# A change to a kernel

A Trainium2 kernel in raw Bass. Each change is traced through the code before it is run; then its result is given, and at the end why.

## The inputs

From the reference program:

~~~python
kernel_name = 'mk_gnn_preln_d4_gnn_r16_4f8170'
~~~

The reference program's inputs, by name, type and shape:

~~~text
x: float32 [625, 512]
src: int32 [20000]
dst: int32 [20000]
edge_attr_4: float32 [20000, 4]
edge_attr_64: float32 [20000, 64]
edge_attr_8: float32 [20000, 8]
edge_type_8: int32 [20000]
edge_weight: float32 [20000]
L0_gnn_W: float32 [512, 1024]
L0_gnn_b: float32 [512]
L1_gnn_basis0: float32 [4, 512, 512]
L1_gnn_comp0: float32 [8, 4]
L1_gnn_bias0: float32 [512]
L1_gnn_loop0: float32 [512, 512]
L1_gnn_basis1: float32 [4, 512, 512]
L1_gnn_comp1: float32 [8, 4]
L1_gnn_bias1: float32 [512]
L1_gnn_loop1: float32 [512, 512]
L2_gnn_W_up0: float32 [128, 128]
L2_gnn_W_up1: float32 [128, 128]
L2_gnn_W_mlp1: float32 [8, 64]
L2_gnn_W_mlp2: float32 [64, 64]
L2_gnn_W_mlp3: float32 [64, 64]
L2_gnn_W_mlp4: float32 [64, 512]
L2_gnn_W_out0: float32 [256, 128]
L2_gnn_W_out1: float32 [256, 128]
L3_gnn_W1: float32 [1088, 512]
L3_gnn_b1: float32 [512]
L3_gnn_W2: float32 [512, 512]
L3_gnn_b2: float32 [512]
L3_gnn_W3: float32 [1024, 512]
L3_gnn_b3: float32 [512]
L3_gnn_W4: float32 [512, 512]
L3_gnn_b4: float32 [512]
L3_gnn_gamma: float32 [512]
L3_gnn_beta: float32 [512]
~~~

## The kernel

This version passes the check below. Parts that the changes do not touch are left out, as marked.

~~~python
import numpy as np
import concourse.bass as bass
from concourse import mybir
from contextlib import ExitStack
FP32 = mybir.dt.float32
BF16 = mybir.dt.bfloat16
FP16 = mybir.dt.float16
I32 = mybir.dt.int32
U32 = mybir.dt.uint32
ALU = mybir.AluOpType
ACT = mybir.ActivationFunctionType
AX = mybir.AxisListType
P = 128
NODES, D, EDGES = 625, 512, 20000
NB, BN = 5, 125
EP = 125
EC = EDGES // EP
# ... lines 18 to 22 left out
NT = NG * TG
RECORD = 80
A64, A8, SMALL, SRC, DST = 0, 64, 72, 77, 78
Y, WEIGHT = 0, 4
RELS, BASES = 8, 4
MUL, HID = 128, 64
CELL = 16
BUCKETS = NB * (P // CELL)
PAIR = 2 * P
NI = (EDGES + NB * (PAIR - 1)) // PAIR + NB * (P // CELL - 1)
NI += (2 - NI) % 4
# ... lines 34 to 40 stand in the diff
NAMED = 0x3F80
SILU_2MOM = 1.679177
EPS = 1e-5
LIMIT = 20.0
# ... lines 45 to 47 left out
class Program:
    def __init__(self, nc, args, out):
        self.nc, self.inp, self.out = nc, args, out
        self.keep = ExitStack()
    def sb(self, name, shape, dt=FP32, ctx=None):
        return (ctx or self.keep).enter_context(self.nc.sbuf_tensor(name, shape, dt))
def constants(pg):
    nc = pg.nc
    pg.iota_free = pg.sb("iota_free", [P, P])
    pg.iota_src = pg.sb("iota_src", [P, PW], FP16)
    pg.iota_lane = pg.sb("iota_lane", [P, PT], BF16)
    pg.iota16 = pg.sb("iota16", [P, P], BF16)
    pg.lane_no = pg.sb("lane_no", [P, 1])
    pg.ident = pg.sb("ident", [P, P])
    pg.ones = pg.sb("ones", [P, P])
    pg.ident16 = pg.sb("ident16", [P, P], BF16)
    pg.before = pg.sb("before", [P, P])
    pg.ones16 = pg.sb("ones16", [P, 1], BF16)
    pg.ln2 = pg.sb("ln2", [P, 1])
    pg.log_bias = pg.sb("log_bias", [P, 1])
    pg.share_bias = pg.sb("share_bias", [P, 1])
    pg.record = pg.sb("slot_record", [P, NT, 4])
    pg.src_row = pg.sb("src_row", [P, NT], U32)
    pg.dst_in_block = pg.sb("dst_in_block", [P, NT])
    pg.block_of_tile = pg.sb("block_of_tile", [P, NT])
    pg.block_of_group = pg.sb("block_of_group", [1, NG], I32)
    pg.slot_row = pg.sb("slot_row", [EP, EC], U32)
    pg.x = pg.sb("x", [BN, NB, D])
    pg.x_stats = pg.sb("x_stats", [BN, NB, 6])
    pg.h_room = pg.sb("h", [P, NB, D])
    pg.h = pg.h_room[0:BN, :, :]
    pg.hT = pg.sb("hT", [P, D // P, NODES])
    pg.iota_twice = pg.hT[:, :, :].rearrange("p f n -> p (f n)")[:, PT:2 * PT].bitcast(BF16)\
        .rearrange("p (t j) -> p t j", j=2)
    pg.sorted = nc.dram_tensor("sorted_records", [NT * P, RECORD], FP32).ap()
    pg.pair_keep, pg.pair_once = ExitStack(), ExitStack()
    pg.pairs = pg.sb("pairs", [P, NB, COEFS + 1, PW], ctx=pg.pair_keep)
    pg.edge_record = pg.sb("edge_record", [P, LANDED, RECORD], ctx=pg.pair_keep)
    pg.last_ends = pg.sb("last_ends", [EP, EARLY - FIRST, 2], ctx=pg.pair_keep)
    pg.pair_src = pg.sb("pair_src", [P, PT], ctx=pg.pair_once)
    pg.pair_cell = pg.sb("pair_cell", [P, PT, CELL], BF16, pg.pair_once)
    pg.pair_high = pg.sb("pair_high", [P, PT, COEFS + 1], BF16, pg.pair_once)
    pg.pair_rest = pg.sb("pair_rest", [P, PT, COEFS], FP16, pg.pair_once)
    pg.pair_lane = pg.sb("pair_lane", [EP, EC], BF16, pg.pair_once)
    pg.pair_tile = pg.sb("pair_tile", [EP, EC], BF16, pg.pair_once)
    pg.key_part = pg.sb("key_part", [EP, 2, EC], FP16, pg.pair_once)
    pg.weight_part = pg.sb("weight_part", [EP, 3, EC], ctx=pg.pair_once)
    pg.weight_16 = pg.sb("edge_weight_16", [EP, 2, EC], BF16, pg.pair_once)
    pg.late_ends = pg.sb("late_ends", [EP, FIRST, 2], ctx=pg.pair_once)
    pg.column_of_item = pg.sb("column_of_item", [1, NI], I32, pg.pair_once)
    room = pg.pairs[:, :, :, :].rearrange("p s n d -> p (s n d)")
    late, rank, empty = (EC - EARLY) * RECORD, EC * BUCKETS, NT * RECORD // 5
    pg.late_record = room[0:EP, 0:late].rearrange("p (j r) -> p j r", r=RECORD)
    pg.bucket_rank = room[0:EP, late:late + rank].rearrange("p (b j) -> p b j", j=EC)
    pg.blank = room[:, late + rank:late + rank + empty]
    halves = room[0:EP, late + rank + empty:late + rank + empty + rank].bitcast(BF16)
    pg.first_in_row = halves[:, 0:rank].rearrange("p (b j) -> p b j", j=EC)
    pg.bucket_mine = halves[:, rank:2 * rank].rearrange("p (b j) -> p b j", j=EC)
    used = late + rank + empty + rank
    pg.bucket_slot = room[0:EP, used:used + rank].rearrange("p (b j) -> p b j", b=BUCKETS)
    pg.emptied = pg.keep.enter_context(nc.semaphore("emptied"))
    pg.x_in = pg.keep.enter_context(nc.semaphore("x_in"))
    pg.record_in = pg.keep.enter_context(nc.semaphore("late_record_in"))
    pg.scattered = pg.keep.enter_context(nc.semaphore("record_scattered"))
    pg.arrived = [pg.keep.enter_context(nc.semaphore(f"arrived{b}")) for b in range(RING * TG)]
    pg.landed = [0] * (RING * TG)
    with nc.semaphore("filled") as filled, nc.Block() as block:
        @block.gpsimd
        def _(pool):
            nc.gpsimd.iota(pg.iota_free[:, :], [[1, P]], base=0, channel_multiplier=0,
# ... lines 118 to 131 left out
            nc.gpsimd.memset(pg.ones[:, :], 1.0).then_inc(filled, 1)
# ... lines 133 to 137 left out
            nc.gpsimd.affine_select(out=pg.before[:, :], in_=pg.ones[:, :], compare_op=ALU.is_gt, fill=0.0,
                                    base=0, pattern=[[1, P]], channel_multiplier=-1)
def place_edges(pg):
    nc = pg.nc
    with ExitStack() as ctx:
        edge_values = pg.h_room[0:EP, :, :].rearrange("p b d -> p (b d)")[:, 0:14 * EC].rearrange("p (n j) -> p n j", j=EC)
        src, rel, dst, block_of, in_block, sub, low, weight, key1, slot, unit = (edge_values[:, n, :] for n in range(11))
        in_block_i, sub_i, low_i = (edge_values[:, n, :].bitcast(I32) for n in range(11, 14))
        ints = pg.sb("ints", [EP, 3, EC], I32, ctx)
        bucket = pg.sb("bucket", [EP, EC], BF16, ctx)
        bucket_no = pg.sb("bucket_no", [P, BUCKETS], BF16, ctx)
        keep, mine = pg.first_in_row, pg.bucket_mine
        rank, late, blank = pg.bucket_rank, pg.late_record, pg.blank
        weight_16 = pg.weight_16
        key_part_i = pg.sb("key_part_i", [EP, 3, EC], I32, ctx)
# ... lines 153 to 178 left out
        sem = {n: ctx.enter_context(nc.semaphore(n)) for n in
# ... lines 180 to 182 left out
        records = pg.inp["edge_floats"].rearrange("(p j) r -> p j r", j=EC)
        def over_buckets(x, buckets):
            return x.rearrange("p (a j) -> p a j", a=1).broadcast_to([EP, buckets, EC])
        def over_j(x):
            return x.rearrange("p (b a) -> p b a", a=1).broadcast_to([EP, x.shape[1], EC])
        @block.sync
        def _(sp):
            sp.dma_start(ints[:, 1, :], pg.inp["dst"].rearrange("(p j) -> p j", j=EC)).then_inc(sem["dst_in"], 16)
            for n, name in ((0, "src"), (2, "edge_type_8")):
                sp.dma_start(ints[:, n, :], pg.inp[name].rearrange("(p j) -> p j", j=EC)).then_inc(sem["ints_in"], 16)
            sp.dma_start(pg.edge_record[0:EP, 0:EARLY, :], records[:, 0:EARLY, :]).then_inc(sem["record_in"], 16)
            sp.dma_start(late[:, :, :], records[:, EARLY:EC, :]).then_inc(sem["record_in"], 16)
# ... lines 195 to 199 left out
            sp.dma_start(pg.x[:, :, :], pg.inp["x"].rearrange("(b p) d -> p b d", p=BN)).then_inc(pg.x_in, 16)
            sp.wait_ge(sem["ints_in"], 32)
        @block.gpsimd
        def _(pool):
# ... lines 204 to 219 left out
            nc.gpsimd.tensor_copy(pg.block_of_tile[:, :].rearrange("p (g k) -> p g k", k=TG),
                                  group_blk[:, :].rearrange("p (g a) -> p g a", a=1).broadcast_to([P, NG, TG]))
# ... lines 222 to 227 left out
        def _(act):
            def fill(to, value):
                parts, size = to.shape
                return nc.scalar.activation(to, pg.ones[0:parts, 0:1].broadcast_to([parts, size]), ACT.Copy,
                                            scale=float(value))
            fill(keep[:, :, :].rearrange("p b j -> p (b j)"), 1.0).then_inc(sem["kept"], 1)
            act.wait_ge(sem["kept"], 1)
            fill(keep[:, :, 0], 0.0).then_inc(sem["kept"], 1)
# ... lines 236 to 240 left out
            nc.scalar.copy(weight[:, 0:EARLY], pg.edge_record[0:EP, 0:EARLY, SMALL + WEIGHT])
            nc.scalar.copy(weight[:, EARLY:EC], late[:, :, SMALL + WEIGHT]).then_inc(sem["weight_read"], 1)
# ... lines 243 to 250 left out
            for ends, at in ((pg.edge_record[0:EP, 0:EARLY, SRC:SRC + 2], slice(0, EARLY)),
                             (pg.late_ends, slice(EARLY, EARLY + FIRST)), (pg.last_ends, slice(EARLY + FIRST, EC))):
                nc.scalar.copy(ends[:, :, 0], ints[:, 0, at])
                nc.scalar.activation(ends[:, :, 1], ints[:, 1, at], ACT.Identity, bias=pg.ones[0:EP, 0:1])
        @block.tensor
        def _(pe):
            pe.wait_ge(sem["rows_counted"], 1)
            nc.tensor.matmul(row_ps[0:EP, 0:BUCKETS], pg.before[0:EP, 0:EP], in_row[:, :], start=True, stop=True)
            nc.tensor.matmul(row_ps[:, 64:64 + BUCKETS], pg.ones[0:EP, :], in_row[:, :],
# ... lines 260 to 264 left out
        def _(dve):
# ... lines 266 to 289 left out
            link(nc.vector.tensor_tensor_scan(out=rank[:, :, :].rearrange("p b j -> p (b j)"),
                                              data0=keep[:, :, :].rearrange("p b j -> p (b j)"),
                                              data1=mine[:, :, :].rearrange("p b j -> p (b j)"),
                                              initial=0.0, op0=ALU.mult, op1=ALU.add))
            nc.vector.tensor_copy(in_row[:, :], rank[:, :, EC - 1]).then_inc(sem["rows_counted"], 1)
# ... lines 295 to 314 left out
            nc.vector.tensor_tensor(group_past[:, :, :],
                                    group_no[:, :].rearrange("p (a g) -> p a g", a=1).broadcast_to([P, NB - 1, NG]),
                                    last_group[:, 0:NB - 1].rearrange("p (b a) -> p b a", a=1)
                                    .broadcast_to([P, NB - 1, NG]), ALU.is_ge).then_inc(sem["group_compared"], 1)
# ... lines 319 to 322 left out
            link(nc.vector.tensor_tensor(start[:, :].rearrange("p (b s) -> p b s", s=8),
                                         begin[:, :].rearrange("p (b s) -> p b s", s=8),
                                         block_base[:, :].rearrange("p (b a) -> p b a", a=1)
                                         .broadcast_to([P, NB, 8]), ALU.add))
# ... lines 327 to 369 left out
def order_pairs(pg):
    nc = pg.nc
    names_ps = pg.pair_once.enter_context(nc.psum_tensor("pair_names_ps", [P, 512], FP32))
    pg.names = names_ps[:, :].bitcast(BF16)[:, 0:PW]
    x_mv = pg.sb("x_mv", [BN, NB, 2], ctx=pg.pair_once)
    x_sd = pg.sb("x_sd", [BN, NB], ctx=pg.pair_once)
    pg.x_rs = pg.sb("x_rs", [BN, NB], ctx=pg.pair_once)
    pg.x_nmr = pg.sb("x_nmr", [BN, NB], ctx=pg.pair_once)
    with ExitStack() as ctx:
        TWOS = BATCH // 2
        lane_hot = pg.sb("pair_lane_hot", [EP, 2, TWOS, P, 2], BF16, ctx)
        BATCHES, WAITED = EC // BATCH, 4
        CLEARED = (EC - EARLY) * RECORD + EC * BUCKETS
        pairs = pg.pairs[:, :, :, :].rearrange("p s n d -> p (s n d)")
        HOTS = pairs.shape[1] - (3 * P + PT) * BATCH
        weight_hot = pairs[0:EP, HOTS:HOTS + 2 * P * BATCH].bitcast(BF16)\
            .rearrange("p (s c q l j) -> p s c q l j", s=2, c=2, q=TWOS, l=P)
        rest_hot = pairs[0:EP, HOTS + 2 * P * BATCH:HOTS + 3 * P * BATCH].bitcast(BF16)\
            .rearrange("p (s j l) -> p s j l", s=2, j=BATCH)
        tile_hot = pairs[0:EP, HOTS + 3 * P * BATCH:].bitcast(BF16)\
# ... lines 390 to 401 left out
        pg.minus_src = room_T[:, PT * COEFS:PT * (COEFS + 1)]
# ... lines 403 to 412 left out
        lanes_hot, keys_hot, weights_hot, rests_hot, free, zeroed, placed, comp_in, chain = (
            ctx.enter_context(nc.semaphore(n)) for n in (
                "pair_lanes_hot", "pair_keys_hot", "pair_weights_hot", "pair_rests_hot", "pair_hot_free", "pair_zeroed", "pair_placed",
                "pair_comp_in", "pair_chain"))
        names_made, masks_made, terms_made, terms_read, coefs_made, high_early, high_late = (
            ctx.enter_context(nc.semaphore(f"pair_{n}")) for n in (
# ... lines 419 to 423 left out
        x_chain, x_var, x_root = (ctx.enter_context(nc.semaphore(f"x_{n}")) for n in ("chain", "var", "root"))
        block = ctx.enter_context(nc.Block())
        @block.sync
        def _(sp):
# ... lines 428 to 431 left out
            sp.wait_ge(pg.x_in, 16)
        @block.gpsimd
        def _(pool):
            nc.gpsimd.memset(zero[:, :], 0.0).then_inc(zeroed, 1)
# ... lines 436 to 443 stand in the diff
            pe.wait_ge(zeroed, 1)
            def column(n):
                return slots_ps[:, n // 2, (n % 2) * PT:(n % 2 + 1) * PT]
# ... lines 447 to 467 left out
            last.then_inc(placed, 1)
# ... lines 469 to 471 left out
            for n in range(RELS):
                for m in range(2):
                    pe.wait_ge(terms_made, 2 * n + m + 1)
                    nc.tensor.matmul(coef_ps[:, m, 0:2 * PT], pg.ident[:, :],
                                     terms[:, m, :, :].rearrange("p n t -> p (n t)"),
# ... lines 477 to 482 stand in the diff
                act.wait_ge(free, i + 1)
                for j in range(BATCH):
                    last = nc.scalar.activation(rest_hot[:, i % 2, j, :], lane_hot[:, i % 2, j // 2, :, j % 2], ACT.Copy,
                                                scale=pg.weight_part[:, 2, bass.ds(BATCH * i + j, 1)])
                last.then_inc(rests_hot, 1)
# ... lines 488 to 495 stand in the diff
                for m in range(2):
                    if k >= 1:
                        act.wait_ge(terms_read, 2 * k + m - 1)
                    for n in range(2):
                        at = r * BASES + 2 * m + n
                        last = nc.scalar.activation(terms[:, m, n, :], masks[:, r, :], ACT.Copy, scale=comp[:, 1, at:at + 1])
# ... lines 502 to 505 left out
            act.wait_ge(x_var, 1)
            nc.scalar.sqrt(x_sd[:, :], x_sd[:, :]).then_inc(x_root, 1)
# ... lines 508 to 513 left out
        def _(dve):
# ... lines 515 to 519 left out
            def over(x, size):
                return x.rearrange("p (q a j) -> p q a j", a=1, j=2).broadcast_to([EP, TWOS, size, 2])
            def numbers(size):
                return pg.iota_twice[0:EP, 0:size, :].rearrange("p (a l) j -> p a l j", a=1)\
                    .broadcast_to([EP, TWOS, size, 2])
# ... lines 525 to 541 left out
            link(nc.vector.tensor_copy(lane_i[:, :], pg.lane_no[:, :]))
            for sb in range(NB):
                last = nc.vector.tensor_scalar(named_i[:, sb:sb + 1], lane_i[:, :], NAMED + sb * BN, None, ALU.add)
            link(last)
# ... lines 546 to 551 stand in the diff
            link(nc.vector.scalar_tensor_tensor(out=key[:, :], in0=slots_ps[:, 0, 0:PT], scalar=1024.0,
                                                in1=key[:, :], op0=ALU.mult, op1=ALU.add))
            nc.vector.tensor_tensor(weight[:, :], weight[:, :], slots_ps[:, 1, PT:2 * PT], ALU.add)
            link(nc.vector.tensor_scalar(key_i[:, :], key[:, :], -1.0, 0.0, ALU.add, ALU.max))
# ... lines 556 to 580 left out
            nc.vector.tensor_tensor(pg.pair_cell[:, :, :],
                                    low[:, :].rearrange("p (t a) -> p t a", a=1).broadcast_to([P, PT, CELL]),
                                    pg.iota16[:, 0:CELL].rearrange("p (a d) -> p a d", a=1)
                                    .broadcast_to([P, PT, CELL]), ALU.is_equal)
            dve.wait_ge(masks_made, RELS)
            for m in range(2):
                for k, r in enumerate(RELS_IN_ORDER[1:]):
                    for n in range(2 * m, 2 * m + 2):
                        c = comp[:, 0, r * BASES + n:r * BASES + n + 1]
                        last = nc.vector.scalar_tensor_tensor(out=coef[:, n, :], in0=masks[:, r, :], scalar=c,
                                                              in1=coef[:, n, :], op0=ALU.mult, op1=ALU.add)
                    if k == RELS - 2:
# ... lines 593 to 609 stand in the diff
            nc.vector.scalar_tensor_tensor(out=pg.x_nmr[:, :], in0=x_mv[:, :, 0], scalar=-1.0, in1=pg.x_rs[:, :],
                                           op0=ALU.mult, op1=ALU.mult)
            for n, (made, m) in enumerate(((high_early, 0), (high_late, 0), (high_late, 1), (high_early, 1))):
# ... lines 613 to 615 left out
                nc.vector.tensor_tensor(pg.pair_rest[:, :, at], early_coefs(m) if early else later_coefs(m),
                                        pg.pair_high[:, :, at], ALU.subtract)
def scatter_records(pg, columns):
    for j in columns:
        pg.nc.gpsimd.indirect_dma_start(
            out=pg.sorted, out_offset=bass.IndirectOffsetOnAxis(ap=pg.slot_row[:, j:j + 1], axis=0),
            in_=pg.edge_record[0:EP, j % EARLY, :], in_offset=None).then_inc(pg.scattered, 16)
def late_records(pg, sp, begin, end):
    sp.dma_start(pg.edge_record[0:EP, begin:end, :],
                 pg.inp["edge_floats"].rearrange("(p j) r -> p j r", j=EC)[:, EARLY + begin:EARLY + end, :])\
        .then_inc(pg.record_in, 16)
def name_ends(pg, begin, ends):
    for n, column in enumerate((SRC, DST)):
        last = pg.nc.scalar.copy(pg.edge_record[0:EP, begin:begin + ends.shape[1], column], ends[:, :, n])
    return last
def build_pairs(pg):
    nc = pg.nc
    ROUND, DVE_TURN = 4, 3
    with ExitStack() as ctx:
# ... lines 635 to 640 left out
        first_hot, off_made, second_hot, cells_made, used, added = (
            ctx.enter_context(nc.semaphore(f"pairs_{n}"))
# ... lines 643 to 645 left out
        def _(sp):
            sp.wait_ge(pg.scattered, 16 * FIRST)
            late_records(pg, sp, 0, FIRST)
# ... lines 649 to 674 left out
        def _(pool):
            with pool.Fori(0, NI // 2) as i:
                for h in range(2):
# ... lines 678 to 681 left out
                    for to, of in ((high, pg.pair_high), (rest, pg.pair_rest)):
                        n = of.shape[2]
                        last = nc.gpsimd.tensor_tensor(to[:, h, :, :, :], cells.broadcast_to([P, 2, n, CELL]),
                                                       of[:, bass.ds(t, 2), :].rearrange("p t (n a) -> p t n a", a=1)
                                                       .broadcast_to([P, 2, n, CELL]), ALU.mult)
                    last.then_inc(cells_made, 1)
        @block.scalar
        def _(act):
            act.sem_inc(second_hot, 1)
            def operand(g, h, second):
# ... lines 692 to 696 left out
                nc.scalar.activation(src_hot[:, h, 1, :], src_off[:, :], ACT.Relu, bias=pg.ones[:, 0:1],
                                     scale=-1.0).then_inc(second_hot, 1)
# ... lines 699 to 705 left out
            for b in range(NB):
                nc.scalar.activation(pg.h[:, b, :], pg.x[:, b, :], ACT.Relu, bias=pg.x_nmr[:, b:b + 1],
                                     scale=pg.x_rs[:, b:b + 1])
        @block.vector
        def _(dve):
# ... lines 711 to 716 left out
            def add(g, h):
# ... lines 718 to 721 left out
                into = pg.pairs[:, :, :, bass.ds(at, CELL)]
# ... lines 723 to 734 left out
def gather_sems(pg, ctx, tag, ring=2):
    nc = pg.nc
    sems = {n: ctx.enter_context(nc.semaphore(f"{tag}_{n}")) for n in ("idx_copied", "gather_free", "passed")}
    sems["arrived"] = pg.arrived
    sems["before"] = list(pg.landed)
# ... lines 740 to 742 left out
def normalize(pg, tag, columns=None, sp_work=None, pool_work=None, pe_work=None, halves=False, room=None, stats=None):
    nc = pg.nc
    with ExitStack() as ctx:
# ... lines 746 to 753 left out
        chain, var, root, scaled, normed, turned, high_made, taken = (
            ctx.enter_context(nc.semaphore(f"{tag}_{n}"))
# ... lines 756 to 758 left out
        def _(dve):
            if given:
                dve.sem_inc(chain, 1)
            else:
                for b in range(NB):
                    last = nc.vector.bn_stats(out=stats[:, b, :], in_=pg.x[:, b, :])
                last.then_inc(chain, 1)
            dve.wait_ge(chain, 1)
            for b in range(NB):
                last = nc.vector.bn_aggr(out=mv[:, b, :], in_=stats[:, b, :])
            last.then_inc(chain, 1)
            dve.wait_ge(chain, 2)
            nc.vector.tensor_scalar(sd[:, :], mv[:, :, 1], EPS, None, ALU.add).then_inc(var, 1)
# ... lines 772 to 788 left out
        def _(act):
# ... lines 790 to 794 left out
            for b in range(NB):
                nc.scalar.activation(pg.h[:, b, :], pg.x[:, b, :], ACT.Relu, bias=nmr[:, b:b + 1],
                                     scale=rs[:, b:b + 1]).then_inc(normed, 1)
# ... lines 798 to 824 left out
def row_on_all(row, partitions):
    return row.rearrange("(a n) -> a n", a=1).broadcast_to([partitions, row.shape[0]])
def weight_rows(w):
    return w.rearrange("(f p) n -> p f n", p=P)
def accumulate(nc, out, pairs):
    for n, (lhsT, rhs) in enumerate(pairs):
        last = nc.tensor.matmul(out, lhsT, rhs, start=(n == 0), stop=(n == len(pairs) - 1))
# ... lines 832 to 834 left out
def pair_columns(pg, sb, n, b):
    return pg.pairs[0:BN, sb, n, b * P:(b + 1) * P]
CONVS = 2
UT = 2 * TG
class ConvLoad:
    def __init__(self, pg, ctx):
        self.full = pg.sb("conv_w", [P, 4, D], ctx=ctx)
        self.w_in, self.w_split = (ctx.enter_context(pg.nc.semaphore(f"conv_{n}")) for n in ("w_in", "w_split"))
class ConvRoom:
    def __init__(self, pg, ctx, load):
# ... lines 845 to 847 left out
        self.spare = pg.pairs[:, :, COEFS, :]
        self.mixed = self.spare[:, :, 0:D].bitcast(BF16).rearrange("p n (a d) -> p n a d", a=2)
        self.bias = pg.sb("conv_bias", [BN, CONVS, D], ctx=ctx)
        self.w_high, self.w_read, self.bias_in = (
            ctx.enter_context(nc.semaphore(f"conv_{n}")) for n in ("w_high", "w_read", "bias_in"))
# ... lines 853 to 869 left out
def pair_high(pg, n):
    return pg.pairs[0:BN, :, n, :].bitcast(BF16)[..., 1::2]
def pair_low(pg, n):
    return pg.pairs[0:BN, :, n, :].bitcast(BF16)[..., 0::2]
def split_pairs(pg, n):
    return pg.nc.vector.tensor_tensor(pair_low(pg, n), pg.pairs[0:BN, :, n, :], pair_high(pg, n), ALU.subtract)
def hT_parts(pg):
    return pg.hT[:, :, :].rearrange("p f n -> p (f n)").bitcast(BF16).rearrange("p (a f n) -> p a f n", a=2, f=4)
def layer0(pg, conv, stats):
    nc = pg.nc
    with ExitStack() as ctx:
# ... lines 881 to 887 left out
        bias_in, counted, made, scaled, turned, high, low, out_made, added, biased, split, chain = (
            ctx.enter_context(nc.semaphore(f"first_{n}")) for n in (
                "bias_in", "counted", "made", "scaled", "turned", "high", "low", "out_made", "added", "biased",
                "split", "chain"))
        w_in, counts_early, counts_late, h_low, high_turned, h_turned, h_high, h_taken = (
            ctx.enter_context(nc.semaphore(f"first_{n}")) for n in (
                "w_in", "counts_early", "counts_late", "h_low", "high_turned", "h_turned", "h_high", "h_taken"))
        w_rest_in = ctx.enter_context(nc.semaphore("first_w_rest_in"))
# ... lines 896 to 990 left out
                nc.scalar.copy(totalT[:, 0, :, :], turn_ps[b % 2][:, :, 0:BN]).then_inc(high, 1)
        @block.gpsimd
        def _(pool):
# ... lines 994 to 1004 stand in the diff
            def link(ins):
                done[0] += 1
                ins.then_inc(chain, 1)
# ... lines 1008 to 1012 left out
            def scale(b):
# ... lines 1014 to 1022 left out
            def add(b):
# ... lines 1024 to 1027 left out
                nc.vector.bn_stats(out=stats[:, b, :], in_=pg.x[:, b, :])
# ... lines 1029 to 1032 left out
            nc.vector.tensor_tensor(linked[1][:, at, :], pg.pairs[0:BN, at, COEFS, :], linked[0][:, at, :],
# ... lines 1034 to 1039 left out
            scale(0)
# ... lines 1041 to 1043 left out
            for b in range(NB):
                total_low(b)
                if b + 1 < NB:
                    scale(b + 1)
# ... lines 1048 to 1052 left out
def relation_conv(pg, c, room, stats):
# ... lines 1054 to 1060 left out
    with ExitStack() as ctx:
# ... lines 1062 to 1064 left out
        ends_named = ctx.enter_context(nc.semaphore(f"rc{c}_ends_named"))
        mix_made, mix_high, mix_taken, mix_read, out_made, chain, h_made, turned_h, h_high, h_taken = (
            ctx.enter_context(nc.semaphore(f"rc{c}_{n}")) for n in
            ("mix_made", "mix_high", "mix_taken", "mix_read", "out_made", "chain", "h_made", "turned_h", "h_high",
             "h_taken"))
        if c == 1:
            pg.attr_parts = nc.dram_tensor("attr_parts", [NG, P, SG], BF16).ap()
            pg.attr8T = nc.dram_tensor("attr8T", [NT, SMALL - A8, P], FP32).ap()
            landing = pg.edge_record
# ... lines 1074 to 1076 left out
            size = NT * (SMALL - A8)
            small = h_room[:, 0:size].rearrange("p (s t a) -> p s t a", s=SETS, t=16)
            halves = h_room[:, size:size + UT * P].bitcast(BF16)
# ... lines 1080 to 1084 left out
            high_made, low_made, turned_made, turned_taken, stored, chunk_read, small_made, small_taken, small_stored = (
                ctx.enter_context(nc.semaphore(f"attr_{n}")) for n in (
                    "high_made", "low_made", "turned_made", "turned_taken", "stored", "chunk_read", "small_made", "small_taken",
                    "small_stored"))
            landed = [ctx.enter_context(nc.semaphore(f"attr_landed{n}")) for n in range(2)]
# ... lines 1090 to 1098 left out
        def _(sp):
            def land(n):
                rows = pg.sorted.rearrange("(t p) r -> p t r", p=P)
                if n >= 2:
                    sp.wait_ge(chunk_read, n - 1)
                at = n % 2 * CU * UT
                sp.dma_start(landing[:, at:at + chunk(n).stop - chunk(n).start, :], rows[:, chunk(n), :])\
                    .then_inc(landed[n % 2], 16)
            if c == 0:
                sp.wait_ge(pg.scattered, 16 * EARLY)
                late_records(pg, sp, FIRST, EARLY)
                for m in range(1, BASES + 2):
                    load_conv_weight(pg, room, sp, m)
            else:
                load_conv_weight(pg, room, sp, FIRST_WEIGHT + 1)
                sp.wait_ge(pg.scattered, 16 * EC)
                land(0)
                land(1)
                load_conv_weight(pg, room, sp, FIRST_WEIGHT + 2)
                for u in range(UNITS):
                    sp.wait_ge(turned_taken, u + 1)
                    sp.dma_start(pg.attr_parts[2 * u:2 * u + 2, :, :].rearrange("g r e -> r g e"),
# ... lines 1121 to 1128 left out
                                 small_turned[:, n, 0:sets.stop - sets.start, :]).then_inc(small_stored, 16)
                sp.wait_ge(stored, 16 * UNITS)
                sp.wait_ge(small_stored, 16 * len(rounds()))
# ... lines 1132 to 1137 stand in the diff
                scatter_records(pg, range(EARLY + FIRST, EC))
        @block.tensor
        def _(pe):
# ... lines 1141 to 1209 left out
        def _(act):
# ... lines 1211 to 1216 left out
            for n in range(STEPS):
# ... lines 1218 to 1226 left out
                if c == 0 and n == NB:
                    act.wait_ge(pg.record_in, 32)
                    name_ends(pg, FIRST, pg.last_ends).then_inc(ends_named, 1)
# ... lines 1230 to 1244 left out
        def _(dve):
# ... lines 1246 to 1294 left out
            def finish(b):
# ... lines 1296 to 1299 left out
                else:
                    link(nc.vector.tensor_tensor(pg.x[:, b, :], pg.x[:, b, :], out_ps[b][0:BN, :], ALU.add))
                    link(nc.vector.tensor_tensor(pg.x[:, b, :], pg.x[:, b, :], bias, ALU.add))
                    nc.vector.bn_stats(out=stats[:, b, :], in_=pg.x[:, b, :])
# ... lines 1304 to 1314 left out
def layers_0_and_1(pg):
    with ExitStack() as ctx:
        conv = ConvLoad(pg, ctx)
        layer0(pg, conv, pg.x_stats)
        room = ConvRoom(pg, ctx, conv)
        normalize(pg, "n1", halves=True, room=room, stats=pg.x_stats)
        for c in range(CONVS):
            relation_conv(pg, c, room, pg.x_stats)
# ... lines 1323 to 1334 left out
def message_pass(pg, tag, tableU, total, room, later):
# ... lines 1336 to 1339 left out
    with ExitStack() as ctx:
# ... lines 1341 to 1357 left out
        (parts_made, cleared, hot_ready, scattered, layer_made, layer_done, low_made,
         tp_ready, t12_ready, turned_made, q_made, msg_dve, msg_act, added) = (
            ctx.enter_context(nc.semaphore(f"u_{n}")) for n in (
                "parts_made", "cleared", "hot_ready", "scattered", "layer_made",
                "layer_done", "low_made", "tp_ready", "t12_ready", "turned_made", "q_made", "msg_dve", "msg_act", "added"))
        attr_in = [ctx.enter_context(nc.semaphore(f"u_attr_in{h}")) for h in range(2)]
# ... lines 1364 to 1367 left out
        def _(sp):
# ... lines 1369 to 1377 left out
            for i in range(FIRST_LOAD + len(loads)):
                for h in range(2):
                    attributes(2 * i + h, h)
                if i >= FIRST_LOAD:
                    for to, src in loads[i - FIRST_LOAD]:
                        sp.dma_start(to, src).then_inc(later.edge_in, 16)
# ... lines 1384 to 1387 left out
        def _(pool):
# ... lines 1389 to 1396 left out
            def gather(r, k):
                b = r * TG + k
                nc.gpsimd.indirect_dma_start(
                    out=got[:, b, :], out_offset=None, in_=tableU,
                    in_offset=bass.IndirectOffsetOnAxis(ap=idx[:, r, k:k + 1], axis=0)).then_inc(arrived[b], 16)
# ... lines 1402 to 1415 left out
        def _(pe):
# ... lines 1417 to 1432 left out
            def scatter(g, h, k):
# ... lines 1434 to 1441 left out
                nc.tensor.matmul(sum_ps[h][0:BN, D:M], hot[:, h * TG + k, :], msg[:, k, D:M],
                                 start=(k == 0), stop=(k == TG - 1)).then_inc(scattered, 1)
# ... lines 1444 to 1460 left out
        def _(act):
            def layer(g, h, n):
                act.wait_ge(layer_made, 3 * g + n + 1 + 6)
                scale = 1.0 / np.sqrt(8.0) if n == 0 else SILU_2MOM / np.sqrt(float(HID))
                to = (hid[0][:, :], hid[1][:, :], hid3[:, h, :])[n]
                nc.scalar.activation(to, mlp_ps[:, 0:HALF], ACT.Silu, scale=float(scale)).then_inc(layer_done, 1)
            def vector_paths(g, h, k):
                t = g * TG + k
                act.wait_ge(t12_ready, t + 1)
                for m, at in enumerate((0, 2, 3, 4)):
                    of = slice(MUL, 2 * MUL) if m else slice(0, MUL)
                    last = nc.scalar.activation(msg[:, k, at * MUL:(at + 1) * MUL], t12[:, k % 2, of], ACT.Copy,
                                                scale=pg.record[:, bass.ds(t, 1), Y + m])
# ... lines 1474 to 1483 left out
        def _(dve):
# ... lines 1485 to 1488 left out
            def hot_group(g, h):
                dve.wait_ge(scattered, g * TG + TG)
                nc.vector.tensor_tensor(
                    hot[:, h * TG:(h + 1) * TG, :],
                    pg.iota_free[:, 0:BN].rearrange("p (a n) -> p a n", a=1).broadcast_to([P, TG, BN]),
                    pg.dst_in_block[:, bass.ds(g * TG, TG)].rearrange("p (k a) -> p k a", a=1)
                    .broadcast_to([P, TG, BN]), ALU.is_equal).then_inc(hot_ready, 1)
            def turn(g, r, k):
                for b in (r * TG + k, r * TG + k + 1):
                    dve.wait_ge(sems["arrived"][b], sems["before"][b] + (g - r) * (16 // RING) + 16)
                nc.vector.tensor_tensor(
# ... lines 1500 to 1502 left out
                    .broadcast_to([P, 2, 3, MUL]), ALU.mult).then_inc(turned_made, 1)
# ... lines 1504 to 1511 left out
            def paths(g, r, k, more):
# ... lines 1513 to 1515 left out
                s0 = got[:, b, 0:MUL].rearrange("p (a u) -> p a u", a=1).broadcast_to([P, 2, MUL])
                dve.wait_ge(scattered, t + TG + 1)
# ... lines 1518 to 1524 left out
                nc.vector.scalar_tensor_tensor(
                    out=msg[:, k, 5 * MUL:8 * MUL].rearrange("p (m u) -> p m u", m=3),
                    in0=tp[:, 2 * MUL:3 * MUL].rearrange("p (a u) -> p a u", a=1).broadcast_to([P, 3, MUL]),
# ... lines 1528 to 1535 left out
            def add(g, h):
                at = nc.vector.value_load(pg.block_of_group[0:1, bass.ds(g, 1)], min_val=0, max_val=NB - 1)
                dve.wait_ge(scattered, (g + 1) * TG + 2 * TG)
# ... lines 1539 to 1558 left out
            dve.sem_inc(scattered, 2 * TG)
# ... lines 1560 to 1573 left out
def edge_mlp_pass(pg, table_src, by_dst, w_attr, w_attr_rest, w2, later, gathers, total):
# ... lines 1575 to 1580 left out
    with ExitStack() as ctx:
# ... lines 1582 to 1592 left out
        (hot_ready, scattered, hotT_ready, pre_ready, grown1, widened1, logged1, den1_ready,
         mish1_ready, low1, two_ready, two_biased, grown2, widened2, logged2, den2_ready, mish2_ready,
         low2, added) = (
            ctx.enter_context(nc.semaphore(f"e_{n}")) for n in (
                "hot_ready", "scattered", "hotT_ready", "pre_ready", "grown1", "widened1",
# ... lines 1598 to 1610 left out
        def _(sp):
# ... lines 1612 to 1617 left out
            for i in range(len(loads)):
# ... lines 1619 to 1621 left out
                for to, src in loads[i]:
                    sp.dma_start(to, src).then_inc(later.tail_in, 16)
# ... lines 1624 to 1655 left out
        def _(pe):
# ... lines 1657 to 1681 left out
            def second_layer(n, g, r, u, i):
# ... lines 1683 to 1686 left out
                pairs = []
                for f in range(4):
                    high, low = upper(first[:, r % 2, f, tile]), first_low[:, r % 2, f, tile]
                    pairs += [(high, w2[:, 0, f, :]), (high, w2[:, 1, f, :]), (low, w2[:, 0, f, :])]
                accumulate(nc, two_ps[:, i, :], pairs).then_inc(two_ready, 1)
            def scatter(n, g, r, u):
# ... lines 1693 to 1701 left out
                last.then_inc(scattered, 1)
# ... lines 1703 to 1716 left out
        def _(act):
# ... lines 1718 to 1721 left out
            def grow2(n, u):
                act.wait_ge(two_biased, 2 * n + 2 + 2)
                act.wait_ge(scattered, n - 1 + 2)
                nc.scalar.activation(act2[:, u, :, :], lin2[:, u, :, :], ACT.Exp).then_inc(grown2, 1)
            def log1(n, u):
                act.wait_ge(widened1, n + 1)
                nc.scalar.activation(act1[:, u, :, :], act1[:, u, :, :], ACT.Ln, scale=LOG_SCALE,
                                     bias=pg.log_bias[:, 0:1]).then_inc(logged1, 1)
            def log2(n, u):
                act.wait_ge(widened2, n + 1)
                nc.scalar.activation(act2[:, u, :, :], act2[:, u, :, :], ACT.Ln, scale=LOG_SCALE,
                                     bias=pg.log_bias[:, 0:1]).then_inc(logged2, 1)
            def share1(n, u):
                act.wait_ge(logged1, n + 1)
                nc.scalar.activation(act1[:, u, :, :], act1[:, u, :, :], ACT.Exp, scale=-1.0,
                                     bias=pg.share_bias[:, 0:1]).then_inc(den1_ready, 1)
            def share2(n, u):
                act.wait_ge(logged2, n + 1)
                nc.scalar.activation(act2[:, u, :, :], act2[:, u, :, :], ACT.Exp, scale=-1.0,
# ... lines 1741 to 1759 left out
        def _(dve):
# ... lines 1761 to 1765 left out
            def hot_rows(g, h):
                dve.wait_ge(scattered, 2 * g - 2 + 2)
                nc.vector.tensor_tensor(
                    hot[:, h * TG:(h + 1) * TG, :],
                    pg.iota16[:, :].rearrange("p (a n) -> p a n", a=1).broadcast_to([P, TG, P]),
                    pg.dst_in_block[:, bass.ds(g * TG, TG)].rearrange("p (k a) -> p k a", a=1)
                    .broadcast_to([P, TG, P]), ALU.is_equal).then_inc(hot_ready, 1)
# ... lines 1773 to 1796 left out
            def add(g, r):
                at = nc.vector.value_load(pg.block_of_group[0:1, bass.ds(g, 1)], min_val=0, max_val=NB - 1)
                dve.wait_ge(scattered, 2 * g + 2 + 2)
# ... lines 1800 to 1828 left out
            dve.sem_inc(scattered, 2)
# ... lines 1830 to 1843 left out
class MessageWeights:
    def __init__(self, pg, ctx):
# ... lines 1846 to 1850 left out
        self.zeroed, self.loaded, self.table_stored = (
            ctx.enter_context(nc.semaphore(f"u_{n}")) for n in ("zeroed", "loaded", "table_stored"))
    def clear(self, pg, pool):
        for to in (self.w1[:, :], self.w2[:, :], self.w3[:, :], self.w4[:, :, :]):
            pg.nc.gpsimd.memset(to, 0.0).then_inc(self.zeroed, 1)
    def load(self, pg, sp):
        sp.wait_ge(self.zeroed, 4)
        for to, src in ((self.w1, "W_mlp1"), (self.w2, "W_mlp2"), (self.w3, "W_mlp3")):
            rows = pg.inp[f"L2_gnn_{src}"].shape[0]
            for n in range(2):
                sp.dma_start(to[n * rows:(n + 1) * rows, n * HID:(n + 1) * HID],
# ... lines 1862 to 1864 left out
class LaterWeights:
    def __init__(self, pg, ctx):
# ... lines 1867 to 1873 left out
        self.edge_in, self.tail_in, self.table_stored = (
            ctx.enter_context(nc.semaphore(f"later_{n}")) for n in ("edge_in", "tail_in", "table_stored"))
# ... lines 1876 to 1893 left out
def up_rows(pg, room, table):
    nc = pg.nc
    with ExitStack() as ctx:
# ... lines 1897 to 1899 left out
        w_in, made, taken = (ctx.enter_context(nc.semaphore(f"up_{n}")) for n in ("w_in", "made", "taken"))
# ... lines 1901 to 1908 left out
        normalize(pg, "n2", stats=pg.x_stats, columns=irreps, sp_work=load, pool_work=lambda pool: room.clear(pg, pool))
# ... lines 1910 to 1931 left out
def out_rows(pg, later, total):
    nc = pg.nc
    scale = SILU_2MOM / np.sqrt(float(HID)) / np.sqrt(float(MUL)) / np.sqrt(2.0 * MUL) / 10.0
    with ExitStack() as ctx:
# ... lines 1936 to 1940 left out
        turned, first_taken, second_taken, made, read, chain = (
            ctx.enter_context(nc.semaphore(f"out_{n}"))
# ... lines 1943 to 1977 left out
        def _(dve):
# ... lines 1979 to 1989 left out
            for b in range(NB):
# ... lines 1991 to 1995 left out
                nc.vector.scalar_tensor_tensor(out=xv, in0=ps[:, MUL:D].rearrange("p (m u) -> p m u", m=3),
                                               scalar=float(scale), in1=xv, op0=ALU.mult, op1=ALU.add)
                link(nc.vector.scalar_tensor_tensor(out=pg.x[:, b, 0:MUL], in0=ps[:, 0:MUL], scalar=float(scale),
                                                    in1=pg.x[:, b, 0:MUL], op0=ALU.mult, op1=ALU.add))
                nc.vector.scalar_tensor_tensor(out=pg.x[:, b, 0:MUL], in0=inner_ps[b % 2][0:BN, 0:MUL],
                                               scalar=float(scale / np.sqrt(3.0)), in1=pg.x[:, b, 0:MUL],
                                               op0=ALU.mult, op1=ALU.add).then_inc(read, 1)
                dve.wait_ge(read, b + 1)
                nc.vector.bn_stats(out=pg.x_stats[:, b, :], in_=pg.x[:, b, :])
# ... lines 2005 to 2014 left out
class EdgeGathers:
    def __init__(self, pg, ctx):
# ... lines 2017 to 2022 left out
        self.attr_in = [ctx.enter_context(pg.nc.semaphore(f"e_attr_in{h}")) for h in range(2)]
# ... lines 2024 to 2026 left out
    def destinations(self, pg, sp, g, h):
        sp.dma_start(self.dst_all[:, h, :], pg.dst_row[bass.ds(g, 1), :].broadcast_to([BN, SG]))\
# ... lines 2029 to 2035 left out
    def gather(self, pg, table, r, k):
        pg.nc.gpsimd.indirect_dma_start(
            out=self.got[:, r * TG + k, :], out_offset=None, in_=table,
            in_offset=bass.IndirectOffsetOnAxis(ap=self.idx[:, r, k:k + 1], axis=0))\
            .then_inc(self.sems["arrived"][r * TG + k], 16)
def edge_tables(pg, later, table, by_dst, w_attr, w_attr_rest, w2, gathers, total):
    nc = pg.nc
    pg.dst_row = nc.dram_tensor("dst_row", [NG, SG], BF16).ap()
    with ExitStack() as ctx:
# ... lines 2045 to 2050 left out
        dst_made, dst_taken, src_made, src_high, src_taken, to_made, to_taken, to_high, w_high, stored, table_stored, cleared = (
            ctx.enter_context(nc.semaphore(f"tables_{n}"))
# ... lines 2053 to 2122 left out
        def _(sp):
            sp.wait_ge(dst_taken, 1)
            to = pg.dst_row.rearrange("g (k p) -> (g k) p", p=P)
            for n, (t0, size) in enumerate(spans):
                sp.dma_start(to[t0:t0 + size, :], dst_turned[0:size, n, :]).then_inc(stored, 16)
# ... lines 2128 to 2138 left out
def node_tail(pg, later, total):
    nc = pg.nc
    with ExitStack() as ctx:
# ... lines 2142 to 2154 left out
        (turned, taken, made, clamped, grown, mish_chain, shared, mished, u_turned, u_taken, out_made, summed,
         h_ready, x_ready, var, root, scaled, normed, chain, final, stored) = (
            ctx.enter_context(nc.semaphore(f"tail_{n}")) for n in (
# ... lines 2158 to 2212 left out
        def _(act):
# ... lines 2214 to 2218 left out
            def mish(b):
# ... lines 2220 to 2222 left out
                nc.scalar.activation(e[:, b, :], e[:, b, :], ACT.Square, bias=pg.ones[0:BN, 0:1]).then_inc(mish_chain, 1)
                act.wait_ge(mish_chain, 3 * b + 2)
                nc.scalar.activation(e[:, b, :], e[:, b, :], ACT.Ln, bias=pg.ones[0:BN, 0:1]).then_inc(mish_chain, 1)
# ... lines 2226 to 2234 left out
            for n, blocks in enumerate(batches):
# ... lines 2236 to 2238 left out
                for b in blocks:
                    nc.scalar.activation(e[:, b, :], e[:, b, :], ACT.Identity, bias=nmr[:, b:b + 1],
                                         scale=rs[:, b:b + 1]).then_inc(normed, 1)
        @block.vector
        def _(dve):
# ... lines 2244 to 2268 left out
            def variance(blocks):
                at = slice(blocks.start, blocks.stop)
                nc.vector.tensor_scalar(sd[:, at], mv[:, at, 1], EPS, None, ALU.add).then_inc(var, 1)
# ... lines 2272 to 2326 left out
    pg = Program(nc, args, out)
# ... lines 2328 to 2349 left out
~~~

## The check

Each version is built for the chip and then run in the instruction-level simulator with its race detector on. The run must end, and the outputs must be finite and agree with the reference within bounds. A version can fail by a data race, a semaphore race, a deadlock, NaN or inf, wrong values, a read of memory that it has not written, or a refusal by the build. The simulator fills memory that was never written with NaN and refuses most reads of bytes that still belong to an earlier tile.

## Change 1, to the kernel above

~~~diff
--- before.py
+++ after.py
@@ -34,7 +34,8 @@
 PT = 2 * NI
 EARLY = EC // 2
 LANDED = EC // 2
-FIRST = 64
+FIRST = 52
+BESIDE = 64
 BATCH = 8
 PW = NB * P
 COEFS = 2 * BASES
@@ -436,8 +437,6 @@
             nc.gpsimd.memset(pairs[:, 0:CLEARED], 0.0)
             pool.wait_ge(pg.emptied, 16 * 5)
             scatter_records(pg, range(0, FIRST))
-            pool.wait_ge(placed, 1)
-            nc.gpsimd.memset(pairs[:, HOTS:], 0.0)
         @block.tensor
         def _(pe):
             pe.sem_inc(free, 2)
@@ -477,6 +476,8 @@
                                      start=(n == 0), stop=(n == RELS - 1)).then_inc(terms_read, 1)
         @block.scalar
         def _(act):
+            def clear(to):
+                nc.scalar.activation(to, pg.ones[:, 0:1].broadcast_to(list(to.shape)), ACT.Copy, scale=0.0)
             size = (HOTS - CLEARED) // (BATCHES - WAITED)
             for i in range(BATCHES):
                 act.wait_ge(lanes_hot, i + 1)
@@ -488,8 +489,9 @@
                 if i >= WAITED:
                     act.wait_ge(pg.emptied, 16 * 5)
                     at = CLEARED + (i - WAITED) * size
-                    to = pairs[:, at:at + size]
-                    nc.scalar.activation(to, pg.ones[:, 0:1].broadcast_to(list(to.shape)), ACT.Copy, scale=0.0)
+                    clear(pairs[:, at:at + size])
+            act.wait_ge(placed, 1)
+            clear(pairs[:, HOTS:])
             act.wait_ge(comp_in, 32)
             for k, r in enumerate(RELS_IN_ORDER):
                 act.wait_ge(masks_made, k + 1)
@@ -546,6 +548,16 @@
             link(nc.vector.tensor_scalar(named_i[:, :], named_i[:, :], 16, None, ALU.arith_shift_left))
             nc.vector.tensor_copy(named[:, :, :], named_i[:, :].bitcast(FP32).rearrange("p (b a) -> p b a", a=1)
                                   .broadcast_to([P, NB, P])).then_inc(names_made, 1)
+            dve.wait_ge(pg.x_in, 16)
+            for b in range(NB):
+                last = nc.vector.bn_stats(out=pg.x_stats[:, b, :], in_=pg.x[:, b, :])
+            last.then_inc(x_chain, 1)
+            dve.wait_ge(x_chain, 1)
+            for b in range(NB):
+                last = nc.vector.bn_aggr(out=x_mv[:, b, :], in_=pg.x_stats[:, b, :])
+            last.then_inc(x_chain, 1)
+            dve.wait_ge(x_chain, 2)
+            nc.vector.tensor_scalar(x_sd[:, :], x_mv[:, :, 1], EPS, None, ALU.add).then_inc(x_var, 1)
             dve.wait_ge(placed, 1)
             nc.vector.tensor_copy(weight[:, :], slots_ps[:, 2, 0:PT])
             link(nc.vector.tensor_copy(key[:, :], slots_ps[:, 0, PT:2 * PT]))
@@ -593,17 +605,6 @@
                         last.then_inc(coefs_made, 1)
                     else:
                         link(last)
-                if m == 0:
-                    dve.wait_ge(pg.x_in, 16)
-                    for b in range(NB):
-                        last = nc.vector.bn_stats(out=pg.x_stats[:, b, :], in_=pg.x[:, b, :])
-                    last.then_inc(x_chain, 1)
-                    dve.wait_ge(x_chain, 1)
-                    for b in range(NB):
-                        last = nc.vector.bn_aggr(out=x_mv[:, b, :], in_=pg.x_stats[:, b, :])
-                    last.then_inc(x_chain, 1)
-                    dve.wait_ge(x_chain, 2)
-                    nc.vector.tensor_scalar(x_sd[:, :], x_mv[:, :, 1], EPS, None, ALU.add).then_inc(x_var, 1)
             dve.wait_ge(x_root, 1)
             nc.vector.reciprocal(pg.x_rs[:, :], x_sd[:, :]).then_inc(x_chain, 1)
             dve.wait_ge(x_chain, 3)
@@ -994,11 +995,10 @@
             at = slice(EARLY_SETS, NB)
             nc.gpsimd.tensor_tensor(linked[1][:, at, :], pg.pairs[0:BN, at, COEFS, :], linked[0][:, at, :],
                                     ALU.subtract).then_inc(counts_late, 1)
-            scatter_records(pg, range(FIRST, FIRST + 5))
             pool.wait_ge(bias_in, 16)
             for b in range(NB):
                 nc.gpsimd.tensor_tensor(pg.x[:, b, :], pg.x[:, b, :], bias[:, :], ALU.add).then_inc(biased, 1)
-            scatter_records(pg, range(FIRST + 5, EARLY))
+            scatter_records(pg, range(FIRST, BESIDE))
         @block.vector
         def _(dve):
             done = [0]
@@ -1132,6 +1132,7 @@
         @block.gpsimd
         def _(pool):
             if c == 0:
+                scatter_records(pg, range(BESIDE, EARLY))
                 pool.wait_ge(pg.record_in, 16)
                 scatter_records(pg, range(EARLY, EARLY + FIRST))
                 pool.wait_ge(ends_named, 1)
~~~

### Trace

1. Hunks in order.
- `FIRST` 64 to 52, new `BESIDE = 64`. Touches `last_ends`, `late_ends`, every scatter range, and the wait for `16 * FIRST` on `pg.scattered`.
- `order_pairs` pool loses `wait_ge(placed, 1)` and the memset of `pairs[:, HOTS:]`.
- Scalar gets a helper `clear`, and after its loop waits `placed` and clears `pairs[:, HOTS:]`.
- Vector's `bn_stats`, `bn_aggr` and `x_sd` block moves from `if m == 0` to before `dve.wait_ge(placed, 1)`.
- `layer0` pool: the scatters 64..68 and 69..79 become one range 52..63 after the bias adds.
- `relation_conv` c == 0 pool: scatter 64..79 first.

2. Do the split edge columns still fit? EC = 160 and EARLY = 80. `late_ends` is [125, 52, 2], filled from `slice(80, 132)`, 52 columns. `last_ends` is [125, 28, 2], filled from `slice(132, 160)`, 28 columns. The shapes match. `last_ends` grows from 128 to 224 bytes a partition and `late_ends` shrinks by 96. The growth in the kept part is 96 bytes, small, and the full total cannot be formed from the printed lines.

3. Is every column scattered once? The ranges are 0..51 in `order_pairs`, 52..63 in `layer0`, 64..79 at the start of conv 0, 80..131 after `record_in` 16, and 132..159 after `ends_named`. That is 52+12+16+52+28 = 160, so the later wait for 16 * EC = 2560 is reachable.

4. Are the record bytes right at each read? `build_pairs` waits for `16 * FIRST` = 832, which is exactly the 52 DMAs issued by then, and loads original columns 80..131 into slots 0..51. Slots 52..79 keep the early records. Scatters 52..79 read slots 52..79, which nobody has overwritten. Scatter j = 80 reads slot 0, j = 131 reads slot 51, j = 132 reads slot 52, and j = 159 reads slot 79. `late_records(pg, sp, FIRST, EARLY)` fills slots 52..79 with columns 132..159, and `name_ends(pg, FIRST, pg.last_ends)` covers slots 52..79. The call for `late_ends` is in left-out lines; its range comes from the shape of `ends`.

5. Is the wait for `16 * EARLY` = 1280 in conv 0 still meaningful? Earlier blocks give 64 * 16 = 1024. The new lines issue 64..79 (+256 = 1280) and then, once `record_in` is 16, issue 80..131 on the same semaphore with no wait between. The Trainium skill's DMA page warns that two DMAs in flight on one semaphore can fill each other's count, so 1280 may arrive with column 79's read unfinished. The load would then overwrite slot 79 early. This is a live suspicion.

6. How does that compare with the order before the change? There, 69..79 were issued last in `layer0` with no printed wait, and conv 0's pool issued 80.. after only `record_in` 16. Do block ends close DMAs? `pg.x_in` and `pg.emptied` are waited for in a later block than the one that issues the x load, so sync-queue DMAs are carried across block ends by semaphore. If pool DMAs are carried likewise, the sharing of the count between 79 and 80 already stood in the order that passes, and the change only shortens the distance. If an unseen line or the block end finishes pool DMAs, the sharing is new. The printed lines do not settle which, so the suspicion remains as a possible fault, not a certain one.

7. Scalar's clear of `pairs[:, HOTS:]`. NI = 21275 // 256 + 35 = 83 + 35 = 118, with remainder correction 0, so PT = 236. The region is (384 + 236) * 8 = 4960 fp32. pairs holds 5 * 9 * 640 = 28800, so HOTS = 23840. CLEARED = 6400 + 6400 = 12800. The loop chunk is (23840 - 12800) / 16 = 690. First chunk: 12800..13489. Last chunk, i = 19: 12800 + 15 * 690 = 23150..23839. The new clear starts at 23840, with no gap or overlap. 4960 elements are under the engine's 64K SBUF limit. The source `pg.ones[:, 0:1]` is written at 1.0 in `constants`, so scale 0.0 gives 0.

8. Who else touches HOTS and above? `rest_hot` is written by Scalar, while `weight_hot` and `tile_hot` are operands of the placing matmuls. Tensor signals `placed` on its last matmul, and by the Trainium skill matmuls complete in program order. Scalar waits for `placed`, so the reads are behind it, and the producers are behind those reads through the hot semaphores. The next reader of these bytes is in `build_pairs`, a later block. The pool's removed wait on `placed` guarded only its own memset, and nothing follows it.

9. Could Scalar's new wait deadlock? Tensor needs `rests_hot`, all 20 of which Scalar signals before this wait, plus `zeroed` from pool and the hot counts from Vector. Scalar then makes its terms. Vector's `masks_made` producer is partly unseen, but Tensor's `terms_made` waits come after `placed`. No cycle shows.

10. Moved statistics. `dve.wait_ge(pg.x_in, 16)` travels with the block, so x has landed. `x_chain` still goes 1, 2, then the reciprocal makes 3. `x_sd` is written by Vector, signalled by `x_var`, square-rooted in place by Scalar, signalled by `x_root`, then read by Vector. `x_mv[:, :, 0]` is read late and is not rewritten. Vector waits there only on a load issued a block earlier, so Tensor cannot be held for ever. The buffers have their own names, and no printed line in between writes them.

11. `layer0`: the bias adds no longer have five scatters ahead of them; they still wait for `bias_in`, and `biased` is counted per block as before. The scatters read `edge_record` and `slot_row` only, which the adds do not touch.

12. Conv 0: SP now holds its weight loads behind scatters 64..79. Pool issues those without waiting on SP, so 1280 is reached. Scalar's `record_in` 32 then follows, then `ends_named`, so the chain ends.

13. Weighing: all counts, ranges and clears agree. The riskiest access is the load into slots 52..79 against the scatter reads of 64..79, closed only by `sp.wait_ge(pg.scattered, 16 * EARLY)`. The same shared count appears to have stood between layer 0's scatters and conv 0's already, so a pass is more likely; a semaphore race there is the main alternative.

Verdict before the run: it passes the check (chance of passing: 62 in 100).

### Result

The version failed with a semaphore race.

~~~text
SemaphoreRace: SP (I-3183) waits for semaphore $103 record_scattered >= 1280, which can be met by Pool (I-3198) (incremented it to 1040), Pool (I-3201) (incremented it to 1056), Pool (I-3204) (incremented it to 1072), Pool (I-3207) (incremented it to 1088), Pool (I-3210) (incremented it to 1104), Pool (I-3213) (incremented it to 1120), Pool (I-3216) (incremented it to 1136), Pool (I-3219) (incremented it to 1152), Pool (I-3222) (incremented it to 1168), Pool (I-3225) (incremented it to 1184), Pool (I-3228) (incremented it to 1200), Pool (I-3231) (incremented it to 1216), Pool (I-3234) (incremented it to 1232), Pool (I-3237) (incremented it to 1248), Pool (I-3240) (incremented it to 1264), Pool (I-3243) (incremented it to 1280) and also by Pool (I-3240) (incremented it to 1264), Pool (I-3243) (incremented it to 1280), Pool (I-3247) (incremented it to 1296), Pool (I-3250) (incremented it t
~~~

## Trying a fix

Step 5 found this fault. SP's wait for `record_scattered` >= 1280 counts columns 64 to 79 (1040 to 1280), but column 80's 1296 can stand in. The message is cut at 1296. Pool must wait for 1280 before column 80, ordering later increments after every counted one.

~~~diff
--- before.py
+++ after.py
@@ -1134,4 +1134,5 @@
             if c == 0:
                 scatter_records(pg, range(BESIDE, EARLY))
+                pool.wait_ge(pg.scattered, 16 * EARLY)
                 pool.wait_ge(pg.record_in, 16)
                 scatter_records(pg, range(EARLY, EARLY + FIRST))
~~~

Eighty scatters give exactly 1280, and Pool issues no further one until that count has arrived, so neither its own wait nor SP's can be met by column 80 or later. Those 80 are all issued before the new wait and need nothing that SP issues behind its own 1280 wait, so no deadlock shows. The final count stays 2560. The main risk is a second fault hidden behind this message, in the moved clear or in left-out lines. Chance of passing: 88 in 100.

The patched version passed the check.

The pass confirms that Pool's wait for 1280 closes the race; the patched version was not run on a chip. It cures the fault. "Pool must wait for 1280 before column 80" is too strong: a second semaphore for columns 80 onward would serve too. The patch gives up the overlap of scatters 80 to 131 with 64 to 79, which their data do not need. The moved statistics and clears passed along with it, not tested alone.

## Why change 1 failed

An increment that a wait does not count is safe when it is ordered after that wait, or after the increments that the wait counted. The race message applies this, and the Trainium skill's DMA page warns likewise of a shared semaphore. On a chip SP could overwrite a slot whose scatter still reads it (not run). Before the change, likely the block ends between `layer0` and conv 0 gave the order.

The trace in hindsight. Step 5 found the fault. Step 6 rightly left open whether Pool DMAs stay open across blocks. Step 13 then leaned on one branch, "The same shared count appears to have stood between layer 0's scatters and conv 0's already, so a pass is more likely", and that is the false step. Its support was that no wait is printed there and that `pg.x_in` and `pg.emptied` are awaited in a later block. A later explicit wait does not show that a block end orders nothing.

The passing code argued the other way. It had `scatter_records(pg, range(FIRST + 5, EARLY))` at the end of `layer0`, the same 1280 wait and the same scatters from `EARLY` on with no printed wait on `pg.scattered`, and the race check accepted it. Had neither the boundary nor a left-out line ordered them, the same complaint would have been due. The message agrees: its list starts just above 1024, so the 64 scatters of earlier blocks are not in doubt.

Step 12's "1280 is reached" is true, but says nothing about which DMAs reach it. The patched version makes that threshold mean the first 80 columns. The recounts in steps 2, 3 and 7 hold.

To carry over. For a wait on a semaphore that several DMAs share, above all when DMAs move across a block boundary into the block of that wait, list every increment that can be in flight at it. If later DMAs on the same semaphore are ordered neither after the wait nor after the counted ones, the threshold no longer proves that those have finished.
